# A change to a kernel

A Trainium2 kernel in raw Bass. Each change is traced through the code before it is run; then its result is given, and at the end why.

## The inputs

From the reference program:

~~~python
kernel_name = 'mk_cond_seq_d2_seqx_r4_2cb022'
~~~

The reference program's inputs, by name, type and shape:

~~~text
x: float32 [128, 64, 256]
cond_1024: float32 [128, 256]
mask_BxS_bf1: bool [128, 64]
L0_cond_g1_w: float32 [256, 256]
L0_cond_g1_b: float32 [256]
L0_cond_b1_w: float32 [256, 256]
L0_cond_b1_b: float32 [256]
L0_cond_a1_w: float32 [256, 256]
L0_cond_a1_b: float32 [256]
L0_cond_g2_w: float32 [256, 256]
L0_cond_g2_b: float32 [256]
L0_cond_b2_w: float32 [256, 256]
L0_cond_b2_b: float32 [256]
L0_cond_a2_w: float32 [256, 256]
L0_cond_a2_b: float32 [256]
L0_cond_ln1_g: float32 [256]
L0_cond_ln1_b: float32 [256]
L0_cond_ln2_g: float32 [256]
L0_cond_ln2_b: float32 [256]
L0_cond_qkv_w: float32 [256, 768]
L0_cond_qkv_b: float32 [768]
L0_cond_proj_w: float32 [256, 256]
L0_cond_proj_b: float32 [256]
L0_cond_fc1_w: float32 [256, 1024]
L0_cond_fc1_b: float32 [1024]
L0_cond_fc2_w: float32 [1024, 256]
L0_cond_fc2_b: float32 [256]
L1_cond_wq: float32 [256, 256]
L1_cond_bq: float32 [256]
L1_cond_wk: float32 [256, 256]
L1_cond_bk: float32 [256]
L1_cond_wv: float32 [256, 256]
L1_cond_bv: float32 [256]
L1_cond_wo: float32 [256, 256]
L1_cond_bo: float32 [256]
L1_cond_ln1_g: float32 [256]
L1_cond_ln1_b: float32 [256]
L1_cond_ada1_w: float32 [256, 512]
L1_cond_ada1_b: float32 [512]
L1_cond_ln2_g: float32 [256]
L1_cond_ln2_b: float32 [256]
L1_cond_ada2_w: float32 [256, 512]
L1_cond_ada2_b: float32 [512]
L1_cond_ff_w1: float32 [256, 1024]
L1_cond_ff_b1: float32 [1024]
L1_cond_ff_w2: float32 [1024, 256]
L1_cond_ff_b2: float32 [256]
~~~

## The kernel

This version passes the check below. Parts that the changes do not touch are left out, as marked.

~~~python
from contextlib import ExitStack
import concourse.bass as bass
from concourse import mybir
F32 = mybir.dt.float32
F32R = mybir.dt.float32r
U8 = mybir.dt.uint8
ALU = mybir.AluOpType
ACT = mybir.ActivationFunctionType
AX = mybir.AxisListType
P = 128
NB, S, D = 128, 64, 256
H, HD = 16, 16
FF = 4 * D
KC = D // P
MC = FF // P
TILE = 512
G = TILE // P
TB = TILE // S
NT = NB * S // TILE
NX, NJ = 2, 4
VB = HD + 1
VROW = H * VB
EPS = 1e-5
GATE = 0.1
SCORE_SCALE = HD ** -0.5
BIG = 2.0 ** 100
ROT = HD // 2
W_QKV, W_PROJ = 0, KC * 3 * D
# ... lines 29 to 35 stand in the diff
        def sb(name, shape, dt=F32):
            return ctx.enter_context(nc.sbuf_tensor(name, shape, dt))
        def bank(name):
            return ctx.enter_context(nc.psum_tensor(name, [P, 512], F32))
        def sem(name):
            return ctx.enter_context(nc.semaphore(name))
        x_tiles = t["x"].rearrange("b s d -> (b s) d").rearrange("(t g p) d -> t p g d", g=G, p=P)
        mid = nc.dram_tensor("mid", [NB * S, D], F32, kind="Internal").ap()
        mid_tiles = mid.rearrange("(t g p) d -> t p g d", g=G, p=P)
        out_tiles = out.rearrange("b s d -> (b s) d").rearrange("(t g p) d -> t p g d", g=G, p=P)
        gates = [nc.dram_tensor(f"gates{n}", [NB, D], F32, kind="Internal").ap() for n in range(2)]
        gbias = [nc.dram_tensor(f"gated_bias{n}", [NB, D], F32, kind="Internal").ap() for n in range(2)]
        gate_tiles = [g.rearrange("(t g b) d -> t b g d", g=G, b=2) for g in gates]
        gbias_tiles = [g.rearrange("(t g b) d -> t b g d", g=G, b=2) for g in gbias]
        mask_rows = nc.dram_tensor("mask_rows", [NB, S], F32, kind="Internal").ap()
        mask_tiles = mask_rows.rearrange("(t b) s -> t (b s)", b=TB)
        wgt = [sb("wgt_hi", [P, W_ALL], F32R), sb("wgt_lo", [P, W_ALL], F32R)]
        TE = G * D
        raw = sb("w_raw", [P, 2 * TE])
        def tokens(ap):
            return ap.rearrange("p (g d) -> p g d", g=G)
        x_buf = sb("x_in", [P, TE])
        x_in = tokens(x_buf[:, :])
        res_buf = sb("x_res", [P, TE])
        x_res = tokens(res_buf[:, :])
        zn_buf = sb("zn", [P, TE])
        zn = tokens(zn_buf[:, :])
        wm = sb("x1_bias", [P, 2 * TE])
        x1b, x1m = tokens(wm[:, 0:TE]), tokens(wm[:, TE:2 * TE])
        gate_buf = sb("gates", [P, 3 * TE])
        gate1, gbias1, gate2 = (tokens(gate_buf[:, n * TE:(n + 1) * TE]) for n in range(3))
        rot = sb("rotation", [P, 3 * TE])
        rot_sin, rot_swap, rot_sum = (rot[:, n * TE:(n + 1) * TE].rearrange("p (r n) -> p r n", r=KC) for n in range(3))
        exps = sb("exps", [P, 2, TILE])
        yb = [sb("y_hi", [P, KC, TILE], F32R), sb("y_lo", [P, KC, TILE], F32R)]
        zb = [sb("z_hi", [P, KC, TILE], F32R), sb("z_lo", [P, KC, TILE], F32R)]
        flat = [sb("q_flat", [P, G, KC, 2, P], F32R), sb("k_flat", [P, G, KC, 2, P], F32R)]
        qpad = [sb(f"q_pad{n}", [P, KC, 2, 2, NX, S], F32R) for n in range(2)]
        kpad = [sb(f"k_pad{n}", [P, KC, 2, NJ, P], F32R) for n in range(2)]
# ... lines 75 to 77 left out
        ot = [sb("ot_hi", [P, NX, P], F32R), sb("ot_lo", [P, NX, P], F32R)]
        hact = sb("hact", [P, 2, TILE])
        hb = [sb("h_hi", [P, 2, TILE], F32R), sb("h_lo", [P, 2, TILE], F32R)]
# ... lines 81 to 84 left out
        bo_bc = sb("bo_bc", [P, D])
        b2_bc = sb("b2_bc", [P, D])
        qk_bias = sb("qk_bias", [P, 2, 2 * KC])
        v_bias = sb("v_bias", [P, 2, NX])
        b1_col = sb("b1_col", [P, 2, MC])
# ... lines 90 to 102 left out
        rtab = sb("rtab", [P, 2, S])
        mrow = sb("mrow", [P, TILE], F32R)
        mean_w = sb("mean_w", [P, P], F32R)
        mask_u8 = sb("mask_u8", [P, S], U8)
# ... lines 107 to 110 left out
        mod_raw = [gate_buf[:, n * KC * D:(n + 1) * KC * D].rearrange("p (k n) -> p k n", k=KC) for n in range(6)]
        ada_raw = [rot[:, n * TE:(n + 1) * TE].rearrange("p (k n) -> p k n", k=KC) for n in range(2)]
        mask01 = exps[:, 0, 0:2 * S].rearrange("p (a s) -> p a s", a=2)
        mask_add = exps[:, 0, 2 * S:3 * S]
        bias_rows = exps[:, 1, :].rearrange("p (n d) -> p n d", n=2)
        cond_sb = hact[:, 0, 0:D]
# ... lines 117 to 120 left out
        B = [bank("B0"), bank("B1")]
        C = bank("C")
        Dk = [bank("D0"), bank("D1")]
        E = bank("E")
# ... lines 125 to 140 left out
        pe_yt, y_scaled, y_aff, y_hi, y_lo = sem("pe_yt"), sem("y_scaled"), sem("y_aff"), sem("y_hi"), sem("y_lo")
        pe_qk, qk_hi, qk_lo = sem("pe_qk"), sem("qk_hi"), sem("qk_lo")
# ... lines 143 to 147 left out
        pe_ot, ot_hi, ot_lo = sem("pe_ot"), sem("ot_hi"), sem("ot_lo")
        pe_proj, proj_gated, proj_read, xres_ready = sem("pe_proj"), sem("proj_gated"), sem("proj_read"), sem("xres_ready")
# ... lines 150 to 152 left out
        pe_zt, z_scaled, z_aff, z_hi, z_lo = sem("pe_zt"), sem("z_scaled"), sem("z_aff"), sem("z_hi"), sem("z_lo")
        pe_f1, gelu, h_hi, h_lo, pe_f2 = sem("pe_f1"), sem("gelu"), sem("h_hi"), sem("h_lo"), sem("pe_f2")
# ... lines 155 to 157 left out
        def upto(u, n, k):
            return u * n + k
# ... lines 160 to 169 left out
        def w_slice(part, base, width, k, lo, n):
            return wgt[part][:, base + k * width + lo:base + k * width + lo + n]
        W_PIECES = ("v", "qk00", "qk01", "qk10", "qk11")
        def qkv_piece(kind, region, turned):
            if kind == "v":
                return region[:, W_QKV:W_PROJ].rearrange("p (k n) -> p k n", k=KC)[:, :, 2 * D:3 * D]
            k, x = int(kind[2]), int(kind[3])
            part = region[:, W_QKV + k * 3 * D:W_QKV + k * 3 * D + 2 * D]
            if turned:
                return part.rearrange("p (n j d x) -> p n j d x", j=NJ, d=HD, x=NX)[:, :, :, :, x]
            return part.rearrange("p (n x j d) -> p n x j d", j=NJ, d=HD, x=NX)[:, :, x, :, :]
        W_AT = (None, slice(W_PROJ, W_FF1), slice(W_FF1, W_FF2), slice(W_FF2, W_ALL))
        def ff_piece(n, region, q):
            if n == 2:
                return region.rearrange("p (k n) -> p k n", k=KC)[:, :, 2 * q * P:2 * (q + 1) * P]
            return region[:, 2 * q * D:2 * (q + 1) * D]
        def w_source(n, layer):
            if n < 2:
                return raw[:, :] if n == 0 else raw[:, W_PROJ:W_FF1]
# ... lines 189 to 191 left out
        def by_seq(ap):
            return ap.rearrange("p (b s) -> p b s", s=S)
# ... lines 194 to 199 left out
        def value_views(pair, b, h):
            dst = vb[h * S:(h + 1) * S, 4 * pair + b:4 * pair + b + 3:2, :].rearrange(
                "p g (n e) -> p g n e", e=2 * VB)[:, :, :, h * VB:h * VB + HD]
            src = B[pair][b * S:(b + 1) * S, :].rearrange("p (g n h d) -> p g n h d", g=2, h=2, d=HD)[:, :, :, h, :]
            return dst, src
        def ones_view(h, lo, n):
            return vb[h * S:(h + 1) * S, lo:lo + n, :].rearrange("p b (n e) -> p b n e", e=2 * VB)[:, :, :, h * VB + HD]
        def head_rows(x):
            return E[:, 0:2 * P].rearrange("p (b x q) -> p b x q", b=2, x=NX)[:, :, x, :]
# ... lines 209 to 212 left out
        NSPREAD = 16 * (NX + NJ)
# ... lines 214 to 235 left out
        def _(sp):
            w = [{k[8:]: v for k, v in t.items() if k.startswith(f"L{n}_cond_")} for n in range(2)]
            def ld(done, dst, src, **kw):
                sp.dma_start(dst, src, **kw).then_inc(done, 16)
# ... lines 240 to 243 left out
            def ld_column(done, dst, vec, p=P):
                ld(done, dst, vec.rearrange("(c p) -> p c", p=p), allow_slow_non_contiguous=True)
            def columns(done, layer, n, mod_bias):
                for k, what in enumerate("gb"):
# ... lines 248 to 250 left out
            def projection(layer, proj_w):
                for c in range(KC):
                    ld(w_in[1], raw[c * half:(c + 1) * half, W_PROJ:W_FF1].rearrange("r (x n) -> r x n", x=NX),
                       proj_w[c * P:(c + 1) * P, :].rearrange("(x r) n -> r x n", x=NX))
            def qk_columns(layer, vecs):
                width = 2 * KC // len(vecs)
                for j in range(NJ):
                    for x in range(NX):
                        for n, vec in enumerate(vecs):
                            ld(bias_in[layer], qk_bias[32 * j + x:32 * (j + 1):NX, layer, n * width:(n + 1) * width],
                               vec.rearrange("(n x j d) -> x j d n", x=NX, j=NJ, d=HD)[x, j],
# ... lines 262 to 268 left out
            qkv = raw[:, W_QKV:W_PROJ].rearrange("p (k n) -> p k n", k=KC)
            def begin():
                ld(cond_in, cond_sb, t["cond_1024"])
                ld(x_loaded, x_in, x_tiles[0])
                for n, m in enumerate(("g1", "b1")):
# ... lines 274 to 276 left out
                qk_columns(0, [w[0]["qkv_b"][0:2 * D]])
                other_columns(0, w[0]["qkv_b"][2 * D:3 * D], w[0]["fc1_b"])
                projection(0, w[0]["proj_w"])
                for n, m in enumerate(("a1", "a2")):
# ... lines 281 to 284 left out
                for n, m in enumerate(("g2", "b2")):
# ... lines 286 to 288 left out
                ld(w_in[3], w_raw[2].rearrange("p (k n) -> p k n", k=MC), rows(w[0]["fc2_w"]))
# ... lines 290 to 299 left out
            def third():
                sp.wait_ge(w_lo[2], 4)
                for n in range(2):
                    ld(mods_in[2], ada_raw[n], rows(w[1][f"ada{n + 1}_w"]))
                    columns(mods_in[2], 1, n, [w[1][f"ada{n + 1}_b"][D:2 * D], w[1][f"ada{n + 1}_b"][0:D]])
# ... lines 305 to 311 left out
                for n, m in enumerate("qkv"):
                    ld(w_in[0], qkv[:, :, n * D:(n + 1) * D], rows(w[1]["w" + m]))
                projection(1, w[1]["wo"])
            def spread_keys(tile, g):
                wait_apart(sp, sp_passed, (pe_s, upto(tile, 2 * G, 2 * g - 2)))
                n = g % 2
                for j in range(NJ):
                    r = slice(32 * j, 32 * (j + 1))
                    sp.dma_start(kpad[n][r, :, :, j, :].rearrange("p c q n -> p (c q) n").bitcast(F32),
                                 flat[1][r, g, :, :, :].rearrange("p c q n -> p (c q) n").bitcast(F32))\
                      .then_inc(spread_in[n], 16)
            def spread_queries(tile, g):
                wait_apart(sp, sp_passed, (pe_s, upto(tile, 2 * G, 2 * g - 2)))
                n = g % 2
                for x in range(NX):
                    sp.dma_start(qpad[n][x:P:NX, :, :, :, x, :].rearrange("p c q b n -> p (c q b) n").bitcast(F32),
                                 flat[0][x:P:NX, g, :, :, :].rearrange("p c q (b n) -> p (c q b) n", b=2).bitcast(F32))\
                      .then_inc(spread_in[n], 16)
            def swap(tile, i):
                wait_apart(sp, sp_passed, (rot_sined, upto(tile - NT, 4, i + 1)), (rot_added, upto(tile - NT, 4, i - 1)))
                for e in range(2):
                    for x in range(NX):
                        sp.dma_start(rot_swap[2 * e + x:P:4, i % KC, :], rot_sin[2 * (1 - e) + x:P:4, i % KC, :])\
                          .then_inc(swapped[i], 16)
            def step(u, n, a, b, c, p):
                if b == 0:
                    wait_apart(sp, sp_passed, (proj_read, upto(u, G, 0)))
                    for h in range(2):
                        r = slice(h * S, (h + 1) * S)
                        sp.dma_start(gate1[r, :, :], gate_tiles[0][u, h].partition_broadcast(S)).then_inc(gate1_in, 16)
                        sp.dma_start(gbias1[r, :, :], gbias_tiles[0][u, h].partition_broadcast(S)).then_inc(gate1_in, 16)
# ... lines 343 to 354 left out
                if c == 0:
                    for h in range(2):
                        sp.dma_start(gate2[h * S:(h + 1) * S, :, :], gate_tiles[1][u - 1, h].partition_broadcast(S))\
# ... lines 358 to 366 left out
                if b == 0:
# ... lines 368 to 370 left out
                    for h in range(2):
                        sp.dma_start(x1b[h * S:(h + 1) * S, :, :], gbias_tiles[1][u, h].partition_broadcast(S))\
                          .then_inc(gbias2_in, 16)
                if known(u) and u == NT:
                    wait_apart(sp, sp_passed, (w_lo[1], 2), (w_lo[0], 2), (proj_read, upto(NT, G, 0)))
                    ld(w_in[2], w_source(2, 1).rearrange("p (k n) -> p k n", k=KC), rows(w[1]["ff_w1"]))
                    ld(w_in[3], w_source(3, 1).rearrange("p (k n) -> p k n", k=MC), rows(w[1]["ff_w2"]))
# ... lines 378 to 397 left out
        def _(pool):
            def begin():
# ... lines 400 to 406 left out
                for buf in kpad:
# ... lines 408 to 435 left out
            def hidden_low(tile, m):
                await_(pool, pe_f2, upto(tile, MC, m - 1))
                pool.wait_ge(h_hi, upto(tile, MC, m + 1))
                pool.tensor_tensor(hb[1][:, m % 2, :], hact[:, m % 2, :], hb[0][:, m % 2, :].bitcast(F32),
                                   ALU.subtract).then_inc(h_lo, 1)
            def bias_of(bias):
                return bias[:, :].rearrange("p (o d) -> p o d", o=1).to_broadcast([P, G, D])
# ... lines 443 to 459 left out
            def ones_columns(tile, pair):
# ... lines 461 to 463 left out
                for h in range(2):
                    src = maskT[h * S:(h + 1) * S, bass.ds((tile - NT) * TB + 4 * pair, 4)]
                    pool.tensor_copy(ones_view(h, 4 * pair, 4), src.rearrange("p (b o) -> p b o", o=1)
                                     .to_broadcast([S, 4, H // 2])).then_inc(v_ones, 1)
# ... lines 468 to 478 left out
            def step(u, n, a, b, c, p):
                if c is not None:
                    second_rstd(u - 1, G - 1)
                if p is not None:
                    hidden_low(u - 2, MC - 2)
                if c is not None:
                    x1_bias(u - 1, c)
                if p is not None:
                    hidden_low(u - 2, MC - 1)
# ... lines 488 to 527 left out
        def _(act):
            def high_piece(n, layer, q):
                act.wait_ge(w_in[n], 16 * (1 + layer))
                if layer == 1 and n == 2:
                    act.wait_ge(pe_f1, upto(NT - 1, MC, 2 * q + 2))
                elif layer == 1:
                    act.wait_ge(pe_f2, upto(NT - 1, MC, 2 * q + 2))
                nc.scalar.copy(ff_piece(n, wgt[0][:, W_AT[n]], q), ff_piece(n, w_source(n, layer), q)).then_inc(w_hi[n], 1)
            def high_weights(n, layer):
                act.wait_ge(w_in[n], 16 * ((1, 2)[n] if layer == 0 else 4))
                if n == 0:
                    for kind in W_PIECES:
                        ins = nc.scalar.copy(qkv_piece(kind, wgt[0], True), qkv_piece(kind, w_source(0, layer), False))
                    ins.then_inc(w_hi[0], 1)
# ... lines 542 to 549 left out
            def second():
                high_weights(1, 0)
                act.wait_ge(pe_gates, 1)
                nc.scalar.activation(hact[:, 1, :], C[:, :], ACT.Tanh).then_inc(gates_tanh, 1)
                for n in (2, 3):
                    for q in range(MC // 2):
# ... lines 556 to 582 left out
            def second_high(tile, pair):
                act.wait_ge(z_aff, upto(tile, 2, pair + 1))
                await_(act, pe_f1, upto(tile, MC, 0))
                nc.scalar.copy(pair_of(zb[0], pair), E[:, :].rearrange("p (c n) -> p c n", c=KC)).then_inc(z_hi, 1)
            def high_qk(tile, layer, i):
# ... lines 588 to 591 left out
                dst = flat[keys][:, :, c, 0, :]
                if layer == 0:
                    act.wait_ge(pe_qk, upto(tile, 4, i + 1))
                    col = KC * keys + c
                    nc.scalar.activation(dst, by_group(qk_bank(i)[:, :]), ACT.Identity,
                                         bias=qk_bias[:, 0, col:col + 1]).then_inc(qk_hi, 1)
                else:
                    act.wait_ge(rot_added, upto(tile - NT, 4, i + 1))
                    nc.scalar.copy(dst, by_group(rot_sum[:, c, :])).then_inc(qk_hi, 1)
            def values(tile, pair):
# ... lines 602 to 605 left out
                for b in range(2):
                    for h in range(2):
                        dst, src = value_views(pair, b, h)
                        nc.scalar.copy(dst, src).then_inc(v_moved, 1)
            def hidden(tile, layer, m):
                act.wait_ge(pe_f1, upto(tile, MC, m + 1))
                await_(act, h_lo, upto(tile, MC, m - 1))
                nc.scalar.activation(hact[:, m % 2, :], C[:, :], ACT.Gelu, bias=b1_col[:, layer, m:m + 1]).then_inc(gelu, 1)
            def hidden_high(tile, m):
                act.wait_ge(gelu, upto(tile, MC, m + 1))
                await_(act, pe_f2, upto(tile, MC, m - 1))
                nc.scalar.copy(hb[0][:, m % 2, :], hact[:, m % 2, :]).then_inc(h_hi, 1)
# ... lines 618 to 624 left out
            def high_heads(u, layer, g):
                act.wait_ge(pe_ot, upto(u, G, g + 1))
                await_(act, pe_proj, upto(u, G, g))
                for x in range(NX):
                    nc.scalar.activation(ot[0][:, x, :].rearrange("p (b q) -> p b q", b=2), head_rows(x), ACT.Identity,
                                         bias=v_bias[:, layer, x:x + 1]).then_inc(ot_hi, 1)
            def step(u, n, a, b, c, p):
                if p is not None:
                    hidden(u - 2, p, MC - 1)
                    hidden_high(u - 2, MC - 1)
# ... lines 635 to 644 left out
                if known(u) and u == NT:
                    act.wait_ge(pe_proj, upto(NT, G, 0))
# ... lines 647 to 661 left out
                if c is not None:
                    hidden(u - 1, c, 0)
                if b is not None:
                    high_heads(u, b, 1)
                if c is not None:
                    hidden_high(u - 1, 0)
                if c is not None:
                    hidden(u - 1, c, 1)
                    hidden_high(u - 1, 1)
# ... lines 671 to 676 left out
                if c is not None:
                    hidden(u - 1, c, 2)
# ... lines 679 to 682 left out
                if c is not None:
                    hidden_high(u - 1, 2)
                if a == 0:
                    high_qk(u + 1, 0, 0)
                if c is not None:
                    hidden(u - 1, c, 3)
# ... lines 689 to 694 left out
                if c is not None:
                    hidden_high(u - 1, 3)
                if a == 1:
                    high_qk(u + 1, 1, 0)
                if b is not None:
                    exponential(u, 3, 0)
                if a == 0:
                    high_qk(u + 1, 0, 2)
                if b is not None:
                    high_heads(u, b, 2)
                if a == 1:
                    high_qk(u + 1, 1, 1)
                if b is not None:
                    move_probs(u, 3, 0)
                    exponential(u, 3, 1)
                if a == 0:
                    high_qk(u + 1, 0, 3)
                if known(u) and u == NT:
                    high_piece(2, 1, 0)
                    high_piece(2, 1, 1)
                if c is not None:
                    hidden(u - 1, c, 4)
                if b is not None:
                    move_probs(u, 3, 1)
                if a == 1:
                    high_qk(u + 1, 1, 2)
                if c is not None:
                    hidden_high(u - 1, 4)
                if b is not None:
                    second_norm(u, 2)
                if a == 1:
                    high_qk(u + 1, 1, 3)
                if a is not None:
                    values(u + 1, 0)
                if c is not None:
                    hidden(u - 1, c, 5)
                    hidden_high(u - 1, 5)
                if b is not None:
                    high_heads(u, b, 3)
                if known(u) and u == NT:
# ... lines 735 to 740 stand in the diff
                if known(u) and u == NT:
                    high_piece(3, 1, 1)
                    high_piece(2, 1, 2)
                if n is not None:
                    first_norm(u + 2)
# ... lines 746 to 762 stand in the diff
            def modulations(dst, scale_w, shift_w):
                for k, src in enumerate((scale_w, shift_w)):
                    for c in range(KC):
                        for q in range(KC):
                            ins = nc.tensor.matmul(dst[:, (2 * k + c) * P:(2 * k + c + 1) * P],
                                                   src[:, q, c * P:(c + 1) * P], condT[:, q, :],
                                                   start=(q == 0), stop=(q == KC - 1))
                ins.then_inc(pe_mods, 1)
            def begin():
                pe.wait_ge(sem_ident, 2)
                pe.wait_ge(cond_in, 16)
                for k in range(KC):
                    ins = nc.tensor.transpose(E[:, k * P:(k + 1) * P], cond_sb[:, k * P:(k + 1) * P], ident[:, :])
                ins.then_inc(pe_cond, 1)
                pe.wait_ge(cond_turned, 1)
                pe.wait_ge(mods_in[0], 16 * 6)
                modulations(Dk[0], mod_raw[0], mod_raw[1])
            def second():
                pe.wait_ge(consts_ready, 2)
                pe.wait_ge(gates_in, 16 * 6)
                for n in range(2):
                    dst = C[:, n * D:(n + 1) * D]
                    for q in range(KC):
                        nc.tensor.matmul(dst, condT[:, q, :], mod_raw[4 + n][:, q, :], start=(q == 0), stop=False)
                    ins = nc.tensor.matmul(dst, ones[:, :], gate_row[:, n, :], start=False, stop=True)
                ins.then_inc(pe_gates, 1)
                pe.wait_ge(mods_in[1], 16 * 6)
                modulations(Dk[1], mod_raw[2], mod_raw[3])
                pe.wait_ge(mask_made, 3)
                nc.tensor.transpose(E[:, 0:P], mask01[:, :, :].rearrange("p a s -> p (a s)"), ident[:, :])\
                    .then_inc(pe_mask, 1)
                pe.wait_ge(mask_turned, 1)
                pe.wait_ge(w_lo[1], 1)
                pe.wait_ge(pad_zero, 4)
            def third():
                pe.wait_ge(mods_in[2], 16 * 10)
                pe.wait_ge(mod_done, 16)
                for n in range(2):
                    modulations(Dk[n], ada_raw[n][:, :, D:2 * D], ada_raw[n][:, :, 0:D])
                pe.wait_ge(mod_done, 32)
                pe.wait_ge(gates_tanh, 1)
                pe.wait_ge(w_lo[2], 4)
                pe.wait_ge(w_lo[3], 4)
            def first_turn(tile, pair, attn):
                pe.wait_ge(xn_ready, upto(tile, G, 2 * pair + 2))
                if attn is not None:
                    pe.wait_ge(*((s_sub, upto(tile - 1, 2 * G, 5)), (pv_norm, upto(tile - 1, 2 * G, 4)))[pair])
                for c in range(KC):
                    for g in range(2):
                        ins = nc.tensor.transpose(y_bank(pair)[:, (2 * c + g) * P:(2 * c + g + 1) * P],
                                                  x_in[:, 2 * pair + g, c * P:(c + 1) * P], ident[:, :])
                ins.then_inc(pe_yt, 1)
            def second_turn(tile, pair):
                pe.wait_ge(zn_ready, upto(tile, G, 2 * pair + 2))
                if pair == 0:
                    pe.wait_ge(proj_read, upto(tile, G, G))
                else:
                    pe.wait_ge(z_lo, upto(tile, 2, 1))
                for c in range(KC):
                    for g in range(2):
                        ins = nc.tensor.transpose(E[:, (2 * c + g) * P:(2 * c + g + 1) * P],
                                                  zn[:, 2 * pair + g, c * P:(c + 1) * P], ident[:, :])
                ins.then_inc(pe_zt, 1)
            def queries_keys(tile, layer, i, attn):
                c, keys = i % KC, i < KC
                if i == 0:
# ... lines 829 to 835 stand in the diff
                    pe.wait_ge(s_sub, upto(tile - 1, 2 * G, 6))
# ... lines 837 to 843 stand in the diff
                else:
                    pe.wait_ge(pv_norm, upto(tile - 1, 2 * G, 7 + pair))
# ... lines 846 to 852 stand in the diff
                    pe.wait_ge(spread_in[g % 2], upto(u, 2 * NSPREAD, (g // 2 + 1) * NSPREAD))
                    if layer == 1 and g == 0:
                        pe.wait_ge(mrow_in, upto(u - NT, 16, 16))
                await_(pe, s_sub, upto(u, 2 * G, 2 * g + b - 1))
                if g == 0 and known(u) and u == 0:
                    pe.wait_ge(*chunk_taken(u, 0, b))
                if g == G - 1 and a is not None:
                    pe.wait_ge(*chunk_taken(u + 1, a, b))
# ... lines 861 to 869 stand in the diff
                ins.then_inc(pe_s, 1)
            def turn_probs(u, g, b, a):
                if g == 0:
                    pe.wait_ge(v_moved, upto(u, 8, 4 * b + 4))
                else:
                    pe.wait_ge(pv_norm, upto(u, 2 * G, 2 * g + b - 1))
                if a is not None and g == 2 and b == 1:
                    pe.wait_ge(y_lo, upto(u + 1, 2, 2))
                if a is not None and g == 3:
                    pe.wait_ge(*chunk_taken(u + 1, a, 2 + b))
                pe.wait_ge(s_exp, upto(u, 2 * G, 2 * g + b + 1))
                for n in range(4):
                    ins = nc.tensor.transpose(B[b][:, n * P:(n + 1) * P], exps[:, b, n * P:(n + 1) * P], ident[:, :])
                ins.then_inc(pe_pt, 1)
            def weigh_values(u, layer, g, b):
                if b == 0 and g % 2 == 0:
                    pe.wait_ge(v_moved, upto(u, 8, 4 * (g // 2) + 4))
                    if layer == 1:
                        pe.wait_ge(v_ones, upto(u - NT, 4, 2 * (g // 2) + 2))
                pe.wait_ge(pt_moved, upto(u, 2 * G, 2 * g + b + 1))
                for c in range(KC):
                    for jp in range(2):
                        n = 2 * c + jp
                        moving = vb[:, 2 * g + b, c * 136:(c + 1) * 136].rearrange("p (x e) -> p x e", x=NX)[
                            :, :, jp * 34:(jp + 1) * 34]
                        ins = nc.tensor.matmul(B[b][:, n * 68:(n + 1) * 68], pt[:, b, n * P:(n + 1) * P], moving,
                                               start=True, stop=True)
                ins.then_inc(pe_pv, 1)
            def turn_heads(u, g, c):
                if g > 0:
                    pe.wait_ge(proj_read, upto(u, G, g))
                elif c is not None:
                    pe.wait_ge(z_lo, upto(u - 1, 2, 2))
                pe.wait_ge(pv_norm, upto(u, 2 * G, 2 * g + 2))
                for b in range(2):
                    ins = nc.tensor.transpose(E[:, b * P:(b + 1) * P], o_sb[:, b, :], ident[:, :])
                ins.then_inc(pe_ot, 1)
            def project(u, g):
# ... lines 908 to 935 stand in the diff
                    scores(u, b, 0, 0, a)
                if c is not None:
                    second_turn(u - 1, 0)
                if b is not None:
                    scores(u, b, 0, 1, a)
                if p is not None:
                    back(u - 2, MC - 2)
                if b is not None:
                    scores(u, b, 1, 0, a)
                    turn_probs(u, 0, 0, a)
                    scores(u, b, 1, 1, a)
                    turn_probs(u, 0, 1, a)
                    weigh_values(u, b, 0, 0)
                    weigh_values(u, b, 0, 1)
                if c is not None:
                    second_turn(u - 1, 1)
                if p is not None:
                    back(u - 2, MC - 1)
                if b is not None:
                    turn_probs(u, 1, 0, a)
                    scores(u, b, 2, 0, a)
                    weigh_values(u, b, 1, 0)
                    turn_probs(u, 1, 1, a)
                    scores(u, b, 2, 1, a)
                    turn_heads(u, 0, c)
                    weigh_values(u, b, 1, 1)
                if c is not None:
                    hidden(u - 1, 0)
                if b is not None:
                    project(u, 0)
                if a is not None:
                    first_turn(u + 1, 0, b)
                    first_turn(u + 1, 1, b)
                if b is not None:
                    turn_heads(u, 1, c)
                if c is not None:
                    hidden(u - 1, 1)
                if b is not None:
                    project(u, 1)
                if c is not None:
                    back(u - 1, 0)
                    hidden(u - 1, 2)
# ... lines 978 to 980 left out
                if c is not None:
                    hidden(u - 1, 3)
# ... lines 983 to 1008 left out
                if c is not None:
                    hidden(u - 1, 4)
# ... lines 1011 to 1014 left out
                if c is not None:
                    hidden(u - 1, 5)
# ... lines 1017 to 1024 left out
                if c is not None:
                    hidden(u - 1, 6)
                if b is not None:
                    project(u, 3)
                if c is not None:
                    back(u - 1, 5)
                    hidden(u - 1, 7)
            program(pe, begin, second, third, step)
        @block.vector
        def _(dve):
            def low_weights(n, layer):
                dve.wait_ge(w_hi[n], layer + 1)
                if n == 0:
                    for kind in W_PIECES:
                        ins = nc.vector.tensor_tensor(qkv_piece(kind, wgt[1], True), qkv_piece(kind, w_source(0, layer), False),
                                                      qkv_piece(kind, wgt[0], True).bitcast(F32), ALU.subtract)
                    ins.then_inc(w_lo[0], 1)
# ... lines 1042 to 1048 left out
            def modulations(layer, n):
                done = 16 * layer + 8 * n
                for c in range(KC):
                    s_psum, t_psum = Dk[n][:, c * P:(c + 1) * P], Dk[n][:, (2 + c) * P:(3 + c) * P]
# ... lines 1053 to 1063 left out
            def begin():
# ... lines 1065 to 1067 left out
                nc.vector.tensor_copy(condT[:, :, :], E[:, 0:KC * P].rearrange("p (k b) -> p k b", k=KC))\
# ... lines 1069 to 1071 left out
                for buf in qpad:
# ... lines 1073 to 1077 left out
            def second():
# ... lines 1079 to 1095 left out
                nc.vector.tensor_copy(maskT[:, :], E[:, 0:P]).then_inc(mask_turned, 1)
                for n in (2, 3):
                    for q in range(MC // 2):
# ... lines 1099 to 1114 left out
            def scale_turned(tile, n, pair, src, turned, ready, done):
                view = src[:, :].rearrange("p (c b s) -> p c b s", c=KC, s=S)
                part = mod_tile[:, n, :, 0, 4 * pair:4 * pair + 4].rearrange("p c (b o) -> p c b o", o=1)\
                    .to_broadcast([P, KC, 4, S])
# ... lines 1119 to 1121 left out
            def shift_turned(tile, n, pair, src, scaled, done):
                view = src[:, :].rearrange("p (c b s) -> p c b s", c=KC, s=S)
                part = mod_tile[:, n, :, 1, 4 * pair:4 * pair + 4].rearrange("p c (b o) -> p c b o", o=1)\
                    .to_broadcast([P, KC, 4, S])
                dve.wait_ge(scaled, upto(tile, 2, pair + 1))
                nc.vector.tensor_tensor(view, view, part, ALU.add).then_inc(done, 1)
            def low_turned(tile, pair, src, dst, high, done):
                dve.wait_ge(high, upto(tile, 2, pair + 1))
                nc.vector.tensor_tensor(pair_of(dst[1], pair), src[:, :].rearrange("p (c n) -> p c n", c=KC),
                                        pair_of(dst[0], pair).bitcast(F32), ALU.subtract).then_inc(done, 1)
# ... lines 1132 to 1135 left out
            def y_low(tile, pair):
                low_turned(tile, pair, y_bank(pair), yb, y_hi, y_lo)
            def z_scale(tile, pair):
                scale_turned(tile, 1, pair, E, pe_zt, mod2_ready, z_scaled)
            def z_shift(tile, pair):
                shift_turned(tile, 1, pair, E, z_scaled, z_aff)
            def z_low(tile, pair):
                low_turned(tile, pair, E, zb, z_hi, z_lo)
# ... lines 1144 to 1151 left out
            def turned_by(tile, i, dst, which, done):
                c, keys = i % KC, i < KC
                col = KC * keys + c
                dve.wait_ge(pe_qk, upto(tile, 4, i + 1))
                nc.vector.scalar_tensor_tensor(out=by_seq(dst[:, c, :]), in0=by_seq(qk_bank(i)[:, :]),
                                               scalar=qk_bias[:, 1, col:col + 1],
                                               in1=rtab[:, which:which + 1, :].to_broadcast([P, TB, S]),
# ... lines 1159 to 1168 left out
            def maximum(u, g, b):
                dve.wait_ge(pe_s, upto(u, 2 * G, 2 * g + b + 1))
                nc.vector.tensor_reduce(mx[:, b, :], A[b][:, :].rearrange("p (h k) -> p h k", k=S), AX.X, ALU.max)\
                    .then_inc(s_max, 1)
            def subtract(u, g, b):
                dve.wait_ge(s_max, upto(u, 2 * G, 2 * g + b + 1))
                await_(dve, pe_pt, upto(u, 2 * G, 2 * g + b - 1))
                nc.vector.tensor_tensor(exps[:, b, :].rearrange("p (h k) -> p h k", k=S),
                                        A[b][:, :].rearrange("p (h k) -> p h k", k=S),
                                        mx[:, b, :].rearrange("p (h o) -> p h o", o=1).to_broadcast([P, 8, S]),
                                        ALU.subtract).then_inc(s_sub, 1)
            def sums_of(b):
                return B[b][:, 0:4 * 68].rearrange("p (n x j e) -> p n x j e", n=4, x=NX, e=VB)
# ... lines 1182 to 1185 left out
            def normalise_heads(u, g, b):
                await_(dve, pe_ot, upto(u, G, g))
                dve.wait_ge(pv_rden, upto(u, 2 * G, 2 * g + b + 1))
                for x in range(NX):
                    p = slice(x * 64, x * 64 + 64)
                    ins = nc.vector.tensor_tensor(
                        o_sb[p, b, :].rearrange("p (n j d) -> p n j d", n=4, j=2), sums_of(b)[p, :, x, :, 0:HD],
                        rden[p, b, :].rearrange("p (n j o) -> p n j o", n=4, o=1).to_broadcast([64, 4, 2, HD]), ALU.mult)
                ins.then_inc(pv_norm, 1)
            def low_heads(u, layer, g):
                dve.wait_ge(ot_hi, upto(u, 8, 2 * g + 2))
                for x in range(NX):
                    hi, lo = (ot[p][:, x, :].rearrange("p (b q) -> p b q", b=2) for p in range(2))
                    nc.vector.scalar_tensor_tensor(out=lo, in0=head_rows(x), scalar=v_bias[:, layer, x:x + 1],
                                                   in1=hi.bitcast(F32), op0=ALU.add, op1=ALU.subtract).then_inc(ot_lo, 1)
            def gate_heads(u, g):
                dve.wait_ge(pe_proj, upto(u, G, g + 1))
                if g == 0:
                    dve.wait_ge(gate1_in, upto(u, 64, 64))
                nc.vector.tensor_tensor(E[:, D:2 * D], E[:, D:2 * D], gate1[:, g, :], ALU.mult).then_inc(proj_gated, 1)
            def residual(u, layer, g):
                if layer == 0:
                    dve.wait_ge(proj_gated, upto(u, G, g + 1))
                else:
                    dve.wait_ge(pe_proj, upto(u, G, g + 1))
                if g == 0:
                    dve.wait_ge(xres_ready, upto(u, 1, 1))
                nc.vector.tensor_tensor(x_res[:, g, :], E[:, D:2 * D], x_res[:, g, :], ALU.add).then_inc(proj_read, 1)
# ... lines 1214 to 1219 left out
            def gate_output(tile, h):
                dve.wait_ge(pe_f2, upto(tile, MC, MC))
                dve.wait_ge(gate2_in, upto(tile, 32, 32))
                acc = Dk[h][:, :].rearrange("p (g d) -> p g d", g=2)
                nc.vector.tensor_tensor(acc, acc, gate2[:, 2 * h:2 * h + 2, :], ALU.mult).then_inc(f2_gated, 1)
            def output(tile, layer, h):
                if layer == 0:
                    dve.wait_ge(f2_gated, upto(tile, 2, h + 1))
                else:
                    dve.wait_ge(pe_f2, upto(tile, MC, MC))
                dve.wait_ge(x1_moved, upto(tile, 16, 16))
                acc = Dk[h][:, :].rearrange("p (g d) -> p g d", g=2)
                part = x1m[:, 2 * h:2 * h + 2, :]
                nc.vector.tensor_tensor(part, acc, part, ALU.add).then_inc(f2_read, 1)
            def step(u, n, a, b, c, p):
                if b is not None:
                    maximum(u, 0, 0)
                if c is not None:
                    z_scale(u - 1, 0)
                if b is not None:
                    subtract(u, 0, 0)
                    maximum(u, 0, 1)
                if c is not None:
                    z_shift(u - 1, 0)
                if b is not None:
                    subtract(u, 0, 1)
                    maximum(u, 1, 0)
                if c is not None:
                    z_low(u - 1, 0)
                if known(u) and u == NT:
                    low_weights(1, 1)
                if b is not None:
                    subtract(u, 1, 0)
                    maximum(u, 1, 1)
                    subtract(u, 1, 1)
                    reciprocals(u, 0, 0)
                    normalise_heads(u, 0, 0)
                    reciprocals(u, 0, 1)
                if c is not None:
                    z_scale(u - 1, 1)
                if b is not None:
                    normalise_heads(u, 0, 1)
                if c is not None:
# ... lines 1263 to 1274 stand in the diff
                    normalise_heads(u, 1, 0)
                    maximum(u, 2, 1)
                    low_heads(u, b, 0)
                    reciprocals(u, 1, 1)
                    subtract(u, 2, 0)
                    normalise_heads(u, 1, 1)
# ... lines 1281 to 1288 stand in the diff
                if b is not None:
                    second_aggregate(u, 0)
                    low_heads(u, b, 1)
                if a is not None:
                    y_shift(u + 1, 0)
                    y_scale(u + 1, 1)
                if b == 0:
                    gate_heads(u, 1)
                if a is not None:
                    y_shift(u + 1, 1)
                if b is not None:
                    residual(u, b, 1)
                if a is not None:
                    y_low(u + 1, 0)
                if b is not None:
                    second_statistics(u, 1)
                if a is not None:
                    y_low(u + 1, 1)
                if b is not None:
                    second_aggregate(u, 1)
                if known(u) and u == NT + 1:
                    low_piece(2, 1, 3)
                    low_piece(3, 1, 2)
                    low_piece(3, 1, 3)
                if a == 0:
                    low_qk(u + 1, 0)
                    low_qk(u + 1, 1)
                if a == 1:
                    sine(u + 1, 0)
                    cosine(u + 1, 0)
                    sine(u + 1, 1)
                    cosine(u + 1, 1)
                if b is not None:
                    reciprocals(u, 2, 0)
                    normalise_heads(u, 2, 0)
                    reciprocals(u, 2, 1)
                    normalise_heads(u, 2, 1)
# ... lines 1326 to 1344 left out
                if b is not None:
                    residual(u, b, 2)
# ... lines 1347 to 1359 left out
                if b is not None:
                    residual(u, b, 3)
# ... lines 1362 to 1378 left out
def rotary_table():
    import numpy as np
    inv = np.float32(1.0) / np.float32(10000.0) ** (np.arange(ROT, dtype=np.float32) / np.float32(ROT))
    angle = np.arange(S, dtype=np.float32)[:, None] * inv[None, :].astype(np.float32)
    d = np.arange(P) % (NX * HD) // NX
# ... lines 1384 to 1386 left out
def kernel(**inputs):
# ... lines 1388 to 1398 left out
    out = nc.dram_tensor("out", (NB, S, D), F32, kind="ExternalOutput").ap()
# ... lines 1400 to 1402 left out
~~~

## The check

Each version is built for the chip and then run in the instruction-level simulator with its race detector on. The run must end, and the outputs must be finite and agree with the reference within bounds. A version can fail by a data race, a semaphore race, a deadlock, NaN or inf, wrong values, a read of memory that it has not written, or a refusal by the build. The simulator fills memory that was never written with NaN and refuses most reads of bytes that still belong to an earlier tile. The race detector takes semaphore waits and drains, with what follows from them, as order. Queue order serves between TensorE's matmuls and transposes, except in the row-tile case below; on another engine it does not order a compute instruction's write after an earlier compute instruction's read, whatever the distance. It also counts as data races, when nothing orders them, two engines on one PSUM bank and 32-partition quadrant, reads included; two matmuls from different row tiles of one tiling mode into one bank and quadrant; and two Pool instructions in which different Q7 cores both read or both write the same 16 partitions, the cores being counted from each operand's start partition. A wait on an engine's compute instruction covers its earlier compute instructions. Most reads of SBUF or PSUM bytes last written under another tensor's name are refused, padding included.

## Change 1, to the kernel above

~~~diff
--- before.py
+++ after.py
@@ -29,7 +29,8 @@
 W_FF1 = W_PROJ + KC * D
 W_FF2 = W_FF1 + KC * FF
 W_ALL = W_FF2 + MC * D
-PASSES = ((0, 0), (1, 0), (0, 1))
+BY_WEIGHTS = ((0, 0), (1, 0), (0, 1))
+BY_TOKENS = ((0, 0), (0, 1), (1, 0))
 def build(nc, t, out):
     ctx = ExitStack()
     with ctx:
@@ -735,6 +736,9 @@
                     high_piece(3, 1, 0)
                 if a is not None:
                     values(u + 1, 1)
+                if c is not None:
+                    hidden(u - 1, c, 6)
+                    hidden_high(u - 1, 6)
                 if known(u) and u == NT - 2:
                     act.wait_ge(pe_v, upto(NT, 2, 0))
                     high_weights(0, 1)
@@ -746,17 +750,16 @@
                     first_columns(u + 2, n)
                 if b is not None:
                     second_columns(u, b)
-                if c is not None:
-                    hidden(u - 1, c, 6)
-                    hidden_high(u - 1, 6)
             program(act, begin, second, third, step)
         @block.tensor
         def _(pe):
-            def product(dst, pairs, first_start=True, last_stop=True, **kw):
-                todo = [(l[p], r[q]) for l, r in pairs for p, q in PASSES]
-                for n, (l, r) in enumerate(todo):
-                    ins = nc.tensor.matmul(dst, l, r, start=first_start and n == 0,
-                                           stop=last_stop and n == len(todo) - 1, **kw)
+            def product(dst, pairs, order, low=None):
+                for p, q in order:
+                    if low is not None and (p, q) == order[-1]:
+                        pe.wait_ge(*low)
+                    for n, (l, r) in enumerate(pairs):
+                        ins = nc.tensor.matmul(dst, l[p], r[q], start=(p, q) == order[0] and n == 0,
+                                               stop=(p, q) == order[-1] and n == len(pairs) - 1)
                 return ins
             def w(base, width, k, lo, n):
                 return [w_slice(p, base, width, k, lo, n) for p in range(2)]
@@ -829,7 +832,7 @@
                     if known(tile) and tile % NT == 0:
                         pe.wait_ge(w_lo[0], layer + 1)
                     pe.wait_ge(y_hi, upto(tile, 2, 2))
-                    pe.wait_ge(y_lo, upto(tile, 2, 2))
+                    pe.wait_ge(y_lo, upto(tile, 2, 1))
                 elif attn is None:
                     pass
                 elif i == 1:
@@ -837,7 +840,8 @@
                 else:
                     pe.wait_ge(pv_norm, upto(tile - 1, 2 * G, 3 + i))
                 product(qk_bank(i)[:, :], [(w(W_QKV, 3 * D, k, D * keys + c * P, P), [yb[q][:, k, :] for q in range(2)])
-                                           for k in range(KC)]).then_inc(pe_qk, 1)
+                                           for k in range(KC)], BY_WEIGHTS,
+                        (y_lo, upto(tile, 2, 2)) if i == 0 else None).then_inc(pe_qk, 1)
             def values(tile, layer, pair, attn):
                 if attn is None:
                     pe.wait_ge(*chunk_taken(tile, layer, 2 + pair))
@@ -846,7 +850,7 @@
                 for g in (2 * pair, 2 * pair + 1):
                     ins = product(B[pair][:, (g % 2) * D:(g % 2 + 1) * D],
                                   [([yb[p][:, k, g * P:(g + 1) * P] for p in range(2)], w(W_QKV, 3 * D, k, 2 * D, D))
-                                   for k in range(KC)])
+                                   for k in range(KC)], BY_TOKENS)
                 ins.then_inc(pe_v, 1)
             def scores(u, layer, g, b, a):
                 if b == 0:
@@ -861,9 +865,10 @@
                 s = slice((2 * g + b) * S, (2 * g + b + 1) * S)
                 for c in range(KC):
                     dst = A[b][:, c * 256:(c + 1) * 256]
-                    ins = product(dst, [([qpad[g % 2][:, c, p, b, :, :].rearrange("p x s -> p (x s)") for p in range(2)],
-                                         [kpad[g % 2][:, c, q, :, b * S:(b + 1) * S] for q in range(2)])],
-                                  last_stop=(layer == 0))
+                    for p, q in BY_WEIGHTS:
+                        ins = nc.tensor.matmul(dst, qpad[g % 2][:, c, p, b, :, :].rearrange("p x s -> p (x s)"),
+                                               kpad[g % 2][:, c, q, :, b * S:(b + 1) * S], start=(p, q) == (0, 0),
+                                               stop=layer == 0 and (p, q) == BY_WEIGHTS[-1])
                     if layer == 1:
                         row = mrow[:, s].rearrange("p (o s) -> p o s", o=1).to_broadcast([P, NJ, S])
                         ins = nc.tensor.matmul(dst, mean_w[:, :], row, start=False, stop=True)
@@ -908,28 +913,31 @@
                 if g == 0 and known(u) and u == NT:
                     pe.wait_ge(w_lo[1], 2)
                 pe.wait_ge(ot_hi, upto(u, 8, 2 * g + 2))
-                pe.wait_ge(ot_lo, upto(u, 8, 2 * g + 2))
-                product(E[:, D:2 * D], [([ot[p][:, x, :] for p in range(2)], w(W_PROJ, D, x, 0, D)) for x in range(NX)])\
-                    .then_inc(pe_proj, 1)
+                product(E[:, D:2 * D], [([ot[p][:, x, :] for p in range(2)], w(W_PROJ, D, x, 0, D)) for x in range(NX)],
+                        BY_TOKENS, (ot_lo, upto(u, 8, 2 * g + 2))).then_inc(pe_proj, 1)
             def hidden(tile, m):
                 if known(tile) and tile == NT and m % 2 == 0:
                     pe.wait_ge(w_lo[2], 4 + m // 2 + 1)
                 if m == 0:
                     pe.wait_ge(z_hi, upto(tile, 2, 2))
-                    pe.wait_ge(z_lo, upto(tile, 2, 2))
                 await_(pe, gelu, upto(tile, MC, m))
-                product(C[:, :], [(w(W_FF1, FF, k, m * P, P), [zb[q][:, k, :] for q in range(2)]) for k in range(KC)])\
-                    .then_inc(pe_f1, 1)
+                product(C[:, :], [(w(W_FF1, FF, k, m * P, P), [zb[q][:, k, :] for q in range(2)]) for k in range(KC)],
+                        BY_WEIGHTS, (z_lo, upto(tile, 2, 2)) if m == 0 else None).then_inc(pe_f1, 1)
             def back(tile, m):
                 if known(tile) and tile == NT and m % 2 == 0:
                     pe.wait_ge(w_lo[3], 4 + m // 2 + 1)
                 if m == 0:
                     await_(pe, f2_read, upto(tile, 2, 0))
-                pe.wait_ge(h_lo, upto(tile, MC, m + 1))
-                for g in range(G):
-                    ins = product(Dk[g // 2][:, (g % 2) * D:(g % 2 + 1) * D],
-                                  [([hb[p][:, m % 2, g * P:(g + 1) * P] for p in range(2)], w(W_FF2, D, m, 0, D))],
-                                  first_start=(m == 0 and g % 2 == 0), last_stop=(m == MC - 1), skip_group_check=True)
+                pe.wait_ge(h_hi, upto(tile, MC, m + 1))
+                for parts in (BY_TOKENS[:2], BY_TOKENS[2:]):
+                    if parts == BY_TOKENS[2:]:
+                        pe.wait_ge(h_lo, upto(tile, MC, m + 1))
+                    for g in range(G):
+                        for p, q in parts:
+                            ins = nc.tensor.matmul(Dk[g // 2][:, (g % 2) * D:(g % 2 + 1) * D],
+                                                   hb[p][:, m % 2, g * P:(g + 1) * P], w_slice(q, W_FF2, D, m, 0, D),
+                                                   start=m == 0 and g % 2 == 0 and (p, q) == (0, 0),
+                                                   stop=m == MC - 1 and (p, q) == (1, 0), skip_group_check=True)
                 ins.then_inc(pe_f2, 1)
             def step(u, n, a, b, c, p):
                 if b is not None:
@@ -1263,12 +1271,15 @@
                     z_shift(u - 1, 1)
                 if p == 0:
                     gate_output(u - 2, 0)
+                if p == 1:
+                    output(u - 2, p, 0)
+                if c is not None:
+                    z_low(u - 1, 1)
+                if p == 0:
                     gate_output(u - 2, 1)
+                    output(u - 2, p, 0)
                 if p is not None:
-                    output(u - 2, p, 0)
                     output(u - 2, p, 1)
-                if c is not None:
-                    z_low(u - 1, 1)
                 if b is not None:
                     reciprocals(u, 1, 0)
                     maximum(u, 2, 0)
@@ -1281,8 +1292,8 @@
                 if b == 0:
                     gate_heads(u, 0)
                 if b is not None:
+                    residual(u, b, 0)
                     subtract(u, 2, 1)
-                    residual(u, b, 0)
                     second_statistics(u, 0)
                 if a is not None:
                     y_scale(u + 1, 0)
~~~

### Trace

1. Hunks in diff order.
 - Constants: `PASSES` becomes `BY_WEIGHTS` (same tuples) and `BY_TOKENS`.
 - ACT step: `hidden(u - 1, c, 6)` and `hidden_high(u - 1, 6)` move up, before the known-step weight pieces and `first_norm`. Touches C, hact, hb[0], pe_f1, h_lo, pe_f2.
 - PE `product`: passes outermost, optional wait `low` before the last pass.
 - PE `queries_keys`: at i == 0 the opening y_lo wait drops from 2 to 1, and the 2 moves before the last pass.
 - PE `values`: BY_TOKENS. `scores`: own loop over BY_WEIGHTS, banks A[b].
 - PE `project`: waits ot_hi, then ot_lo only before the last pass. Writes `E[:, D:2 * D]`.
 - PE `hidden`: the z_lo wait moves before the last pass. Writes C.
 - PE `back`: h_hi first, h_lo before the third pass, g inside each part. Writes Dk.
 - DVE step: order of gate_output, output and z_low changes; residual(u, b, 0) goes before subtract(u, 2, 1).

2. `product`, flags. For KC = 2 and BY_WEIGHTS the sequence is (0,0)k0 with start, (0,0)k1, (1,0)k0, (1,0)k1, wait, (0,1)k0, (0,1)k1 with stop. One start, one stop, six matmuls, the same set of terms as before. In BY_TOKENS p indexes the token side and (1,0) is last, so a token-low operand is first read after the `low` wait. In BY_WEIGHTS the token side is q and (0,1) is last, with the same result.

3. `queries_keys`, i == 0. Is y_bank(0) free when the first matmul writes qk_bank(0)? The bank helpers are left out. From the waits, first_turn pair 0 uses s_sub 5 (the last subtract on A[0] before chunk 3), pair 1 uses pv_norm 4 (B[1]), and i == 1 uses s_sub 6 (A[1]). That suggests qk_bank(0) = y_bank(0) = A[0]. For tile 0, `y_lo` >= 1 says y_low(0,0) has finished reading it; y_low(0,1) may still run, on the other bank. `y_hi` >= 2 covers all of yb[0], and yb[1] is read only after y_lo >= 2. Later i follow that wait. On what is printed this closes.

4. `values` and `scores`. In values the second g's start clears the bits of the whole bank, but the first g's group is finished by then, so its data stay. Scores keeps the old order and leaves stop false for layer 1, where the mask matmul stops. Both close.

5. `back`, bits. At m = 0: g0 (0,0) has start, clears Dk[0]'s bits and overwrites columns 0 to 255; g0 (0,1) adds. g1 (0,0) has no start, finds clear bits, overwrites columns 256 to 511; g1 (0,1) adds. g2 and g3 do the same in Dk[1]. The third part adds (1,0) for all four without a start. At m = 3 everything adds. At m = 7 stop falls on (1,0) of each g. The Trainium skill's PSUM page gives exactly this idiom: one clear per bank, later disjoint columns overwrite where bits are clear.

6. `back`, data. hb[0] comes from ACT with h_hi, hb[1] from Pool with h_lo. `pe.wait_ge(h_hi, upto(tile, MC, m + 1))` covers the first eight matmuls, h_lo the rest. Reuse of both halves waits pe_f2, incremented by the last matmul. Closed.

7. `hidden`. The bank is C; z_low reads E, so an early start shares no bank with it. zb[0] is covered by z_hi 2. wgt[1] for FF1 is read in pass (1,0) before the z_lo wait: z_hi follows ACT's wait on z_aff, a DVE increment later than DVE's setup pieces in queue, so they are covered. At tile NT the explicit w_lo[2] wait remains. Closed.

8. `project`. Which accesses did the old ot_lo wait guard besides ot[1]? DVE writes the low half with
`nc.vector.scalar_tensor_tensor(out=lo, in0=head_rows(x), ...)`, and `head_rows` is `E[:, 0:2 * P]`, columns 0 to 255 of bank E. The projection writes `E[:, D:2 * D]`, columns 256 to 511. E is one [P, 512] fp32 bank of 2 KiB, all four quadrants. So PE writes and DVE reads the same bank.

9. Order between them, u = 0, g = 0. ACT's high_heads raises ot_hi to 2. DVE low_heads starts after `dve.wait_ge(ot_hi, upto(u, 8, 2 * g + 2))`, threshold 2. PE project starts after `pe.wait_ge(ot_hi, upto(u, 8, 2 * g + 2))`, also 2. The four high-token matmuls (x = 0, 1 with (0,0), then with (0,1)) go out before `ot_lo` >= 2. Both sides are released by the same increment.

10. Could another PE wait cover low_heads? Before project(u, 0) PE passes weigh_values(u, 1, 1), waiting on pt_moved, and hidden(u-1, 0), waiting on z_hi, gelu and z_lo. The z_lo increments come from DVE z_low, earlier in DVE's queue than low_heads(u, b, 0). turn_heads(u, 0, c) waits pv_norm 2, earlier too. pt_moved 4 needs s_exp 4 and so subtract(u, 1, 1), again before low_heads. Nothing PE waited on is raised by low_heads or by a later DVE instruction. In the opposite direction low_heads does not wait for the projection: DVE waits pe_proj only in gate_heads and residual, later in its queue. The pair is unordered both ways.

11. The disjoint columns do not help: the Trainium skill's PSUM page says two engines on one bank and quadrant collide whatever the address, and must be guarded by bank. In `project`, tile NT adds only `w_lo[1]`, a DVE increment issued before this step's low_heads. Every g has the same pattern.

12. DVE reorder. For p == 0: gate_output 0 (f2_gated 1), z_low, gate_output 1 (2), output 0 waits 1, output 1 waits 2. For p == 1 output(0) waits pe_f2. z_low waits z_hi 2, which depends on z_aff 2, already issued. PE's back(u-2, 7) follows second_turn(u-1, 1), which needs only z_lo 1 from earlier. No cycle. residual(u, b, 0) waits pe_proj 1; PE reaches project(u, 0) without needing subtract(u, 2, 1). Closed.

13. ACT move. hidden 6 waits pe_f1 7 and h_lo 5. PE's hidden(u-1, 6) precedes project(u, 3) and needs gelu 6, from ACT hidden 5, printed earlier. The PE lines between are partly left out; no cycle shows in the printed ones.

14. Weighing: arithmetic, flags and progress hold in all hunks. The one fault is in `project`: high-token matmuls into bank E are unordered with DVE's low_heads reads of E, already in the first tile with attention, on every schedule as far as ordering goes. A PSUM bank conflict, reported as a data race, is the forecast.

Verdict before the run: it fails with a data race (chance of passing: 3 in 100).

### Result

The version failed with a data race.

~~~text
PsumBankConflict: PSUM bank conflict (core 0): PE WRITE(E) and the earlier DVE READ(E) both use PSUM bank 7, partitions 0-31, and nothing orders them: the earlier instruction is DVE instruction #90 and engine PE is only synchronized with DVE instructions through #83.
Prior Instruction I-9336 : DVE TensorScalarPtr out=[dt.float32r@ot_lo_set+128:[[256, 128], [1, 128]]] in=[dt.float32@E_set+64:[[512, 128], [128, 2], [1, 64]], dt.float32@v_bias_set+1:[[4, 128], [1, 1]], dt.float32@ot_hi_set+128:[[256, 128], [1, 128]]] op0=AluOpType.add reverse0=False op1=AluOpType.subtract reverse1=False apply_transpose=False is_tensor_scalar_addr=False is_scalar_tensor_tensor=True is_tensor_tensor_scan=False negate_second_output=False  update:S[ot_lo]++1
Current Instruction I-4471 :  PE Matmult wait:S[ot_hi]>=2 out=[dt.float32@E_set+256:[[512, 128], [1, 256]]] in=[dt.float32r@wgt_hi_set+1536:[[6144, 128], [1, 256]], dt.float32r@ot_hi_set:[[256, 128], [1, 128]]] start_tensor_calc=True stop_tensor_calc=False tile_size=(128, 128) tile_position=(0, 0) 
~~~

## Trying a fix

Steps 8 to 11 found it: the DVE read of E is `low_heads` with x = 1 (#90, `E_set+64`), and the PE write at `E_set+256` is the opening matmul of `project`, released by ot_hi>=2 while PE is ordered only through #83. The `ot_lo` wait must precede every write to E.

~~~diff
--- before.py
+++ after.py
@@ -914,6 +914,7 @@
                     pe.wait_ge(w_lo[1], 2)
                 pe.wait_ge(ot_hi, upto(u, 8, 2 * g + 2))
+                pe.wait_ge(ot_lo, upto(u, 8, 2 * g + 2))
                 product(E[:, D:2 * D], [([ot[p][:, x, :] for p in range(2)], w(W_PROJ, D, x, 0, D)) for x in range(NX)],
-                        BY_TOKENS, (ot_lo, upto(u, 8, 2 * g + 2))).then_inc(pe_proj, 1)
+                        BY_TOKENS).then_inc(pe_proj, 1)
             def hidden(tile, m):
                 if known(tile) and tile == NT and m % 2 == 0:
~~~

With `ot_lo` at 2 * g + 2 before the first matmul, both DVE reads of E precede the projection for every g. `low_heads` needs only ot_hi and stands before `gate_heads` and `residual`, so the wait closes no cycle. The other delayed waits guard reads of E or, likely, the other turn bank, not the bank being written. The risk left is a second fault in the reordered DVE and ACT steps, whose neighbours are partly left out. Chance of passing: 87 in 100.

The patched version passed the check.

The run confirms that waiting for `ot_lo` before the first projection matmul cures the fault; it was not run on a chip. Given up is the overlap of the high-token matmuls with `low_heads`; the pass order and the other hunks stay, none tested alone. "guard reads of E or, likely, the other turn bank" omits `h_lo`: `hidden_low` reads `hact` and `hb[0]`, no PSUM. For g = 2 and 3, the place of `low_heads` is left out. "every write to E" is too wide: it is right for the writes of `project`, but `turn_heads` writes E for the same g before `low_heads` can run, since `ot_hi` follows `pe_ot`.

## Why change 1 failed

The deciding rule, in the check's text and on the Trainium skill's PSUM page, is that two engines need order per bank and quadrant, whatever the address. Before the change, the `ot_lo` wait stood ahead of the whole product and so ordered the bank as well as `ot[1]`.

A chip would be harmed too if the accesses overlap: the PSUM page gives a collision error and mostly wrong read data. Not run.

The trace in hindsight. Steps 8 to 11 decided it, and they hold.

Step 12 has two false phrases. "residual(u, b, 0) waits pe_proj 1" holds for layer 1; in layer 0 it waits `proj_gated` 1, raised by `gate_heads` after `pe_proj` 1. "needs only z_lo 1" omits `zn_ready` 4, which `second_turn` also awaits for pair 1. Neither alters the finding.

Step 3 rested on left-out bank helpers, and step 13 on partly left-out PE lines. The patched version keeps both changes and passed, so the check settles those doubts for that version only.

To carry over. When a wait is moved later so that matmuls start earlier, check what else it guarded besides the operand it names, above all another engine's read or write in the destination PSUM bank and quadrant, whatever the columns.
